# A change to a kernel

A Trainium2 kernel in raw Bass. Each change is traced through the code before it is run; then its result is given, and at the end why.

## The inputs

From the reference program:

~~~python
kernel_name = 'mk_gnn_resnorm_d4_gnn_r32_1f9c45'
~~~

The reference program's inputs, by name, type and shape:

~~~text
x: float32 [3125, 32]
src: int32 [53125]
dst: int32 [53125]
edge_attr_10: float32 [53125, 10]
edge_attr_3: float32 [53125, 3]
edge_attr_32: float32 [53125, 32]
edge_weight: float32 [53125]
L0_gnn_W1a: float32 [32, 128]
L0_gnn_b1a: float32 [128]
L0_gnn_W2a: float32 [128, 32]
L0_gnn_b2a: float32 [32]
L0_gnn_W1b: float32 [32, 128]
L0_gnn_b1b: float32 [128]
L0_gnn_W2b: float32 [128, 32]
L0_gnn_b2b: float32 [32]
L1_gnn_W1: float32 [10, 16]
L1_gnn_W2: float32 [16, 896]
L3_gnn_W_gat: float32 [32, 256]
L3_gnn_att_src: float32 [8, 32]
L3_gnn_att_dst: float32 [8, 32]
L3_gnn_bias_gat: float32 [32]
L3_gnn_w1: float32 [32, 128]
L3_gnn_b1: float32 [128]
L3_gnn_w2: float32 [128, 32]
L3_gnn_b2: float32 [32]
L3_gnn_g1: float32 [32]
L3_gnn_be1: float32 [32]
L3_gnn_g2: float32 [32]
L3_gnn_be2: float32 [32]
~~~

## The kernel

This version passes the check below. Parts that the changes do not touch are left out, as marked.

~~~python
from contextlib import ExitStack
import numpy as np
import concourse.bass as bass
from concourse import mybir
ALU = mybir.AluOpType
ACT = mybir.ActivationFunctionType
F32 = mybir.dt.float32
BF16 = mybir.dt.bfloat16
I32 = mybir.dt.int32
AX = mybir.AxisListType
N, E, D = 3125, 53125, 32
HID = 128
HEADS = 8
P = 128
TILES = 8
GROUP = P * TILES
QUAD = 4
NG = -(-E // GROUP)
NGL = NG + 2
NITER = NG // 2
NB = -(-(N + 1 + P) // P)
NT = NB * P
# ... lines 23 to 29 left out
HID_SCALE = 2.0 ** 0.5 / 10.0 ** 0.5 / 16.0 ** 0.5
# ... lines 31 to 34 left out
        self.nc, self.ctx, self.ins = nc, ctx, ins
        self.layer_sems = []
    def sem(self, name):
        self.layer_sems.append(self.nc.alloc_semaphore(name))
        return self.layer_sems[-1]
# ... lines 40 to 43 left out
    def sems(self, name, n):
        return [self.sem(f"{name}{i}") for i in range(n)]
    def sb(self, name, shape, dt=F32, ctx=None):
        return (ctx or self.ctx).enter_context(self.nc.sbuf_tensor(name, shape, dt))
    def ps(self, name, ctx, shape=(P, 512), dt=F32):
        return ctx.enter_context(self.nc.psum_tensor(name, list(shape), dt))
    def dram(self, name, shape, dt=F32):
        return self.nc.dram_tensor(name, shape, dt, kind="Internal")
# ... lines 52 to 94 left out
def rows_of(table):
    return table[:, :].rearrange("(j p) w -> p j w", p=P)
def blank(tile, w):
    return over(tile[:, 0:w].unsqueeze(1), [P, NB, w])
def over(ap, shape):
    return ap.to_broadcast(shape)
# ... lines 101 to 104 left out
    def step(eng, ins):
        count[0] += 1
        ins.then_inc(sem, 1)
        eng.wait_ge(sem, count[0])
    return step
def in_parts(dve, step, x, parts, rest):
    step(dve, dve.tensor_copy(parts[:, :, 0, :], x))
    step(dve, dve.tensor_tensor(rest[:, 0], x, parts[:, :, 0, :], ALU.subtract))
# ... lines 113 to 118 stand in the diff
    step(dve, dve.tensor_scalar(st[:, 0, :], st[:, 0, :], -1.0 / D, None, ALU.mult))
# ... lines 120 to 129 left out
def setup(k, t):
    nc, ins = k.nc, k.ins
    loaded, sq_ready, sqrt_done, dve_step = (
        k.sem("setup_loaded"), k.sem("norm2_ready"), k.sem("norm_ready"), k.sem("setup_dve"))
    with ExitStack() as ctx:
        sq = k.sb("sq", [P, NGL * TILES, 3], F32, ctx)
        n2 = k.sb("n2", [P, NGL * TILES], F32, ctx)
# ... lines 137 to 164 left out
def windows(k, t):
    nc, ins = k.nc, k.ins
    loaded, spans_ready, stored, dve_step = k.sem("win_loaded"), k.sem("win_spans"), k.sem("win_stored"), k.sem("win_dve")
    ends_d = k.dram("win_ends_d", [NGL, 2])
    with ExitStack() as ctx:
# ... lines 170 to 179 left out
        def _(sp):
            sp.dma_start(nodes[:], ins["dst_idx"].rearrange("(g n) -> g n", n=GROUP)).then_inc(loaded, 16)
            sp.dma_start(dst[:], ins["dst_idx"].rearrange("(g p u) -> p g u", p=P, u=TILES)).then_inc(loaded, 16)
            sp.dma_start(t.iota[:], ins["iota"].partition_broadcast(P)).then_inc(loaded, 16)
# ... lines 184 to 189 left out
        def _(dve):
# ... lines 191 to 201 left out
            step(dve, dve.tensor_copy(t.base[:], lo))
# ... lines 203 to 208 stand in the diff
    loaded = k.sem(f"{tag}_loaded")
    hid_done, relu_done = k.sems(f"{tag}_hid", n), k.sems(f"{tag}_relu", n)
    out_done, add_done = k.sems(f"{tag}_out", n), k.sems(f"{tag}_add", n)
    with ExitStack() as ctx:
# ... lines 213 to 221 left out
        xT = k.sb(f"{tag}_xT", [D, NT], F32, ctx) if xT_ap is None else xT_ap
# ... lines 223 to 275 left out
    nc, ins = k.nc, k.ins
    loaded, tick, sp_tick = k.sems("l0_loaded", 2), k.sem("l0_tick"), k.sem("l0_sp_tick")
    gathered, mul_done, mm_done = k.sems("l0_gathered", 4), k.sems("l0_mul", 4), k.sems("l0_mm", 4)
    rows_ready, rows_free = k.sems("l0_rows", 4), k.sems("l0_rows_free", 4)
    sig_done, eq_done = k.sems("l0_sig", 2), k.sems("l0_eq", 2)
    added = {"dst": k.sem("l0_added_dst"), "src": k.sem("l0_added_src")}
    dve_step, filled = k.sem("l0_dve"), k.sem("l0_filled")
    LOADS = 5
# ... lines 284 to 286 left out
    row = {s: [k.sb(f"l0_{s}_row{b}", [P, GROUP], I32, ctx) for b in range(2)] for s in ("dst", "src")}
    eq = {s: [k.sb(f"l0_{s}_eq{b}", [P, TILES, P], F32, ctx) for b in range(2)] for s in ("dst", "src")}
    to = {s: [k.sb(f"l0_{s}_to{b}", [P, TILES], I32, ctx) for b in range(2)] for s in ("dst", "src")}
    before = k.sb("l0_before", [P, TILES, P], F32, ctx)
# ... lines 291 to 294 left out
    rows = [k.sb(f"l0_rows{q}", [P, 2, QUAD, 2 * D], F32, ctx) for q in range(4)]
# ... lines 296 to 372 left out
                def step(ins_):
                    count[0] += 1
                    ins_.then_inc(dve_step, 1)
                    dve.wait_ge(dve_step, i * (2 * EQ_STEPS) + (b * EQ_STEPS + count[0]))
# ... lines 377 to 432 left out
    nc, ins = k.nc, k.ins
    loaded, tick, sp_tick = k.sems("w0_loaded", 2), k.sem("w0_tick"), k.sem("w0_sp_tick")
    gathered, used, at_done, eq_done, of_done = (
        k.sems("w0_gathered", 2), k.sems("w0_used", 2), k.sem("w0_at"), k.sem("w0_eq"), k.sem("w0_of"))
    fetched, sig_done, mul_done, mm_done = k.sem("w0_fetched"), k.sem("w0_sig"), k.sem("w0_mul"), k.sem("w0_mm")
    hid_done, relu_done = k.sem("w0_hid"), k.sem("w0_relu")
    rows_ready, rows_free, dve_step = k.sem("w0_rows"), k.sem("w0_rows_free"), k.sem("w0_dve")
    wts, added_dst, added_src = k.sem("w0_wts"), k.sem("w0_added_dst"), k.sems("w0_added_src", 2)
    LOADS = 6
# ... lines 442 to 449 left out
    at, of, eq = ([k.sb(f"w0_{name}{b}", [P, TILES, P], F32, ctx) for b in range(2)] for name in ("at", "of", "eq"))
    to = [k.sb(f"w0_to{b}", [P, TILES], I32, ctx) for b in range(2)]
    before = k.sb("w0_before", [P, TILES, P], F32, ctx)
# ... lines 453 to 536 left out
                def step(ins_):
                    count[0] += 1
                    ins_.then_inc(dve_step, 1)
                    dve.wait_ge(dve_step, g * STEPS + count[0])
# ... lines 541 to 616 left out
    loaded, var_ready, std_ready, dve_step, stored, done = (
        k.sem("l0n_loaded"), k.sem("l0n_var"), k.sem("l0n_std"), k.sem("l0n_dve"), k.sem("l0n_stored"), k.sem("l0n_done"))
# ... lines 619 to 673 left out
def l1_edges_general(k, t, ctx):
    nc, ins = k.nc, k.ins
    loaded, tick, sp_tick = k.sems("l1_loaded", 2), k.sem("l1_tick"), k.sem("l1_sp_tick")
    wts, wts_done = k.sem("l1_weights"), k.sem("l1_weights_done")
    gathered, dots_done, comps_done = k.sems("l1_gathered", 4), k.sems("l1_dots", 4), k.sems("l1_comps", 4)
    turned, hid_done, turn_copied, relu_done = k.sem("l1_turned"), k.sem("l1_hid"), k.sem("l1_turn_copied"), k.sem("l1_relu")
# ... lines 680 to 686 stand in the diff
    Q_STEPS = 4
    idx = {s: [k.sb(f"l1_{s}_idx{b}", [P, TILES], I32, ctx) for b in range(2)] for s in ("dst", "src")}
    row = [k.sb(f"l1_row{b}", [P, GROUP], I32, ctx) for b in range(2)]
    emb = [k.sb(f"l1_emb{b}", [10, GROUP], F32, ctx) for b in range(2)]
    eq = [k.sb(f"l1_eq{b}", [P, TILES, P], F32, ctx) for b in range(2)]
    to = [k.sb(f"l1_to{b}", [P, TILES], I32, ctx) for b in range(2)]
# ... lines 693 to 706 left out
    rows = [k.sb(f"l1_rows{q}", [P, QUAD, D], F32, ctx) for q in range(4)]
    p_turn, p_hid, p_sum = (k.ps(f"l1_p{n}", ctx) for n in ("turn", "hid", "sum"))
# ... lines 709 to 715 left out
    def _(sp):
        def load(g, b):
            for s in ("src", "dst"):
                sp.dma_start(idx[s][b][:], idx_d[s][g]).then_inc(loaded[b], 16)
            sp.dma_start(row[b][:], row_d[g].partition_broadcast(P)).then_inc(loaded[b], 16)
# ... lines 721 to 727 left out
        with sp.Fori(0, NITER) as i:
            for b in range(2):
                sp.wait_ge(gathered[2 * b], (i + 1) * (32 * QUAD))
                sp.wait_ge(gathered[2 * b + 1], (i + 1) * (32 * QUAD))
                sp.wait_ge(eq_done[b], i + 1)
# ... lines 733 to 739 left out
    def _(pool):
        def gather(q, u):
            b, c = q // 2, QUAD * (q % 2) + u
            for s, at in (("src", 0), ("dst", 1)):
                pool.indirect_dma_start(
                    out=xg[q][:, u, at, :], out_offset=None, in_=t.x1[:],
                    in_offset=bass.IndirectOffsetOnAxis(ap=idx[s][b][:, c:c + 1], axis=0)).then_inc(gathered[q], 16)
# ... lines 747 to 756 stand in the diff
                gather(q, u)
        with pool.Fori(0, NITER) as i:
            for q in range(4):
# ... lines 760 to 764 left out
                for u in range(QUAD):
# ... lines 766 to 779 stand in the diff
    def _(dve):
        step = chained(wts_done)
# ... lines 782 to 789 left out
        def dots(q, nth, g, turns, step):
# ... lines 791 to 794 left out
            for s in range(2):
                ins_ = dve.tensor_tensor(pr[:, :, s, :, :], xg[q][:, :, s, 8:D].rearrange("p t (u i) -> p t u i", i=3),
# ... lines 797 to 801 left out
        def first_step(ins_):
            first[0] += 1
            ins_.then_inc(dve_step, 1)
            dve.wait_ge(dve_step, first[0])
        dots(0, 0, 0, 32 * QUAD, first_step)
        with dve.Fori(0, NITER) as i:
            for q in range(4):
                b, half, c = q // 2, q % 2, QUAD * (q % 2)
                g = i * 2 + b
                count = [1]
                def step(ins_):
                    count[0] += 1
                    ins_.then_inc(dve_step, 1)
                    dve.wait_ge(dve_step, i * (4 * Q_STEPS) + (q * Q_STEPS + count[0]))
# ... lines 816 to 892 left out
    def _(pe):
# ... lines 894 to 896 left out
        def turn(q, nth, feat_turn):
# ... lines 898 to 918 left out
        with pe.Fori(0, NITER) as i:
            for q in range(4):
# ... lines 921 to 934 left out
                pe.wait_ge(rows_ready[(q - 1) % 4], i + (1 if q == 0 else 2))
# ... lines 936 to 940 left out
def l1_edges_windows(k, t, ctx):
    nc, ins = k.nc, k.ins
    loaded, tick, sp_tick = k.sems("w1_loaded", 2), k.sem("w1_tick"), k.sem("w1_sp_tick")
    wts, wts_done = k.sem("w1_weights"), k.sem("w1_weights_done")
    gathered, dots_done, comps_done = k.sems("w1_gathered", 4), k.sems("w1_dots", 4), k.sems("w1_comps", 4)
    at_done, of_done, fetched, placed = k.sem("w1_at"), k.sem("w1_of"), k.sem("w1_fetched"), k.sem("w1_placed")
# ... lines 947 to 953 stand in the diff
    Q_STEPS = 4
    idx = [k.sb(f"w1_idx{b}", [P, TILES], I32, ctx) for b in range(2)]
    row = [k.sb(f"w1_row{b}", [P, GROUP], I32, ctx) for b in range(2)]
    win = [k.sb(f"w1_win{b}", [P, 3, D], BF16, ctx) for b in range(2)]
    at = [k.sb(f"w1_at{b}", [P, TILES, P], BF16, ctx) for b in range(2)]
    of = [k.sb(f"w1_of{b}", [P, TILES, P], F32, ctx) for b in range(2)]
# ... lines 960 to 962 left out
# ... lines 963 to 968 stand in the diff
# ... lines 969 to 971 left out
    rows = [k.sb(f"w1_rows{b}", [P, D], F32, ctx) for b in range(2)]
# ... lines 973 to 981 left out
    def _(sp):
        def load(g, b):
            w = sp.value_load(t.base[0:1, bass.ds(g, 1)], min_val=0, max_val=N)
            sp.dma_start(idx[b][:], idx_d[g]).then_inc(loaded[b], 16)
            sp.dma_start(row[b][:], row_d[g].partition_broadcast(P)).then_inc(loaded[b], 16)
# ... lines 987 to 1003 left out
    def _(pool):
        def gather(q, u):
            b, c = q // 2, QUAD * (q % 2) + u
# ... lines 1007 to 1014 stand in the diff
                gather(q, u)
        with pool.Fori(0, NITER) as i:
            for q in range(4):
# ... lines 1018 to 1024 left out
                if q % 2 == 1:
                    g = i * 2 + b
                    w = pool.value_load(t.base[0:1, bass.ds(g, 1)], min_val=0, max_val=N)
# ... lines 1028 to 1036 stand in the diff
    def _(dve):
        step = chained(wts_done)
# ... lines 1039 to 1042 left out
        dve.wait_ge(wts, 16 * len(parts))
# ... lines 1044 to 1053 stand in the diff
            dve.wait_ge(gathered[q], turns)
            dve.wait_ge(placed, n_placed)
            nv = t.nvec[:, g, :].rearrange("p (u i) -> p u i", i=3)[:, c:c + QUAD, :]
            for s in range(2):
                ins_ = dve.tensor_tensor(pr[:, :, s, :, :], xg[q][:, :, s, 8:D].rearrange("p t (u i) -> p t u i", i=3),
                                         over(nv.unsqueeze(2), [P, QUAD, 8, 3]), ALU.mult)
            step(ins_)
# ... lines 1061 to 1063 left out
        def first_step(ins_):
# ... lines 1065 to 1071 stand in the diff
                b, half, c = q // 2, q % 2, QUAD * (q % 2)
                g = i * 2 + b
                count = [1]
                def step(ins_):
                    count[0] += 1
                    ins_.then_inc(dve_step, 1)
                    dve.wait_ge(dve_step, i * (4 * Q_STEPS) + (q * Q_STEPS + count[0]))
# ... lines 1079 to 1090 left out
                dots((q + 1) % 4, q + 1, i * 2 + (q + 1) // 2, (i + (2 if q == 3 else 1)) * (16 * QUAD),
# ... lines 1092 to 1106 stand in the diff
                w = over(t.wgain[:, g, c:c + QUAD].unsqueeze(2), [P, QUAD, 8])
# ... lines 1108 to 1121 left out
    def _(act):
        for q in range(4):
            act.sem_inc(comps_done[q], 1)
        act.sem_inc(rows_ready, 2)
        act.sem_inc(rows_free, 1)
# ... lines 1127 to 1135 left out
                     x[:, :, 8:D].rearrange("p a (u i) -> p a i u", i=3)).then_inc(comps_done[q], 1)
# ... lines 1137 to 1142 stand in the diff
        components(0, 0, 16 * QUAD)
        act.wait_ge(wts_done, 4)
        turn(0, 1)
        with act.Fori(0, NITER) as i:
            for q in range(4):
# ... lines 1148 to 1159 stand in the diff
    @block.tensor
    def _(pe):
        pe.sem_inc(mm_done, 2)
        pe.wait_ge(wts_done, 10)
        def fetch(q, at_turn):
            b, c = q // 2, QUAD * (q % 2)
            pe.wait_ge(at_done, at_turn)
            for u in range(QUAD):
                for part in range(3):
                    mm = pe.matmul(p_fetch[q % 2][:, u * D:(u + 1) * D], at[b][:, c + u, :], win[b][:, part, :],
                                   start=(part == 0), stop=(part == 2))
            mm.then_inc(fetched, 1)
        def turn(q, nth, feat_turn):
# ... lines 1173 to 1213 left out
def residual_nodes(k, tag, t, load, combine, out):
    nc = k.nc
    loaded, var_ready, std_ready, dve_step, stored, done = (
        k.sem(f"{tag}_loaded"), k.sem(f"{tag}_var"), k.sem(f"{tag}_std"), k.sem(f"{tag}_dve"), k.sem(f"{tag}_stored"),
        k.sem(f"{tag}_done"))
    with ExitStack() as ctx:
        sums = [k.sb(f"{tag}_s{n}", [P, NB, table.shape[1]], F32, ctx) for n, table in enumerate(load)]
        c, q, st = (k.sb(f"{tag}_c", [P, NB, D], F32, ctx), k.sb(f"{tag}_q", [P, NB, D], F32, ctx),
                    k.sb(f"{tag}_st", [P, 4, NB], F32, ctx))
        block = ctx.enter_context(nc.Block())
        @block.sync
        def _(sp):
            for tile, table in zip(sums, load):
                sp.dma_start(tile[:], rows_of(table)).then_inc(loaded, 16)
            if out is not None:
                sp.wait_ge(done, 1)
                sp.dma_start(rows_of(out), t.x[:]).then_inc(stored, 16)
                sp.wait_ge(stored, 16)
        @block.scalar
        def _(act):
            std_of(act, st, var_ready, std_ready, 1)
        @block.vector
        def _(dve):
            step = chained(dve_step)
            dve.wait_ge(loaded, 16 * len(load))
            combine(dve, step, sums)
            step(dve, dve.tensor_tensor(t.x[:], t.x[:], sums[0][:, :, 0:D], ALU.add))
            layer_norm(dve, step, t.x[:], t.x[:], c[:], q[:], st, var_ready, std_ready, 1)
            dve.sem_inc(done, 1)
def l2_edges_general(k, t, ctx):
    nc, ins = k.nc, k.ins
    loaded, tick, sp_tick = k.sems("l2_loaded", 2), k.sem("l2_tick"), k.sem("l2_sp_tick")
    gathered, mul_done, mm_done = k.sems("l2_gathered", 4), k.sems("l2_mul", 4), k.sems("l2_mm", 4)
    rows_ready, rows_free, eq_done = k.sems("l2_rows", 4), k.sems("l2_rows_free", 4), k.sems("l2_eq", 2)
    added, filled = k.sems("l2_added", 2), k.sem("l2_filled")
    LOADS = 3
    W = D + 1
    idx = {s: [k.sb(f"l2_{s}_idx{b}", [P, TILES], I32, ctx) for b in range(2)] for s in ("dst", "src")}
    row = [k.sb(f"l2_row{b}", [P, GROUP], I32, ctx) for b in range(2)]
    eq = [k.sb(f"l2_eq{b}", [P, TILES, P], F32, ctx) for b in range(2)]
    to = [k.sb(f"l2_to{b}", [P, TILES], I32, ctx) for b in range(2)]
    xg = [k.sb(f"l2_xg{q}", [P, QUAD, D], F32, ctx) for q in range(4)]
    msg = [k.sb(f"l2_msg{q}", [P, QUAD, W], F32, ctx) for q in range(4)]
    rows = [k.sb(f"l2_rows{q}", [P, QUAD, W], F32, ctx) for q in range(4)]
# ... lines 1258 to 1363 left out
    nc, ins = k.nc, k.ins
    loaded, tick, sp_tick = k.sems("w2_loaded", 2), k.sem("w2_tick"), k.sem("w2_sp_tick")
    at_done, eq_done, fetched, mul_done, mm_done = (
        k.sem("w2_at"), k.sem("w2_eq"), k.sem("w2_fetched"), k.sem("w2_mul"), k.sem("w2_mm"))
    rows_ready, rows_free, added = k.sem("w2_rows"), k.sem("w2_rows_free"), k.sems("w2_added", 4)
    LOADS = 4
    TABLES = 4
    W = D + 1
# ... lines 1372 to 1375 left out
    at, eq = ([k.sb(f"w2_{name}{b}", [P, TILES, P], F32, ctx) for b in range(2)] for name in ("at", "eq"))
    to = [k.sb(f"w2_to{b}", [P, TILES], I32, ctx) for b in range(2)]
    msg = [k.sb(f"w2_msg{b}", [P, TILES, W], F32, ctx) for b in range(2)]
    rows = [k.sb(f"w2_rows{b}", [P, TILES, W], F32, ctx) for b in range(2)]
# ... lines 1380 to 1497 left out
    nc, ins = k.nc, k.ins
    picked = k.sem("l3s_picked")
    loaded, dve_step, mm_done, copied, stored, done = (
        k.sem("l3s_loaded"), k.sem("l3s_dve"), k.sem("l3s_mm"), k.sem("l3s_copied"), k.sem("l3s_stored"), k.sem("l3s_done"))
# ... lines 1502 to 1550 left out
    nc, ins = k.nc, k.ins
    loaded, tick, sp_tick = k.sems("l3m_loaded", 2), k.sem("l3m_tick"), k.sem("l3m_sp_tick")
    gathered, kept, spread = k.sems("l3m_gathered", 4), k.sems("l3m_kept", 4), k.sems("l3m_spread", 4)
    read, put = k.sem("l3m_read"), k.sems("l3m_put", QUAD)
    eq_done, diag_done, mm_done, red_done, new_done = (
        k.sems("l3m_eq", 2), k.sem("l3m_diag"), k.sem("l3m_mm"), k.sem("l3m_red"), k.sem("l3m_new"))
    consts, dve_step = k.sem("l3m_consts"), k.sem("l3m_step")
    LOADS = 3
    W = D + HEADS
    idx = {s: [k.sb(f"l3m_{s}_idx{b}", [P, TILES], I32, ctx) for b in range(2)] for s in ("dst", "src")}
    row = [k.sb(f"l3m_row{b}", [P, GROUP], I32, ctx) for b in range(2)]
    neq = [k.sb(f"l3m_neq{b}", [P, TILES, P], BF16, ctx) for b in range(2)]
    to = [k.sb(f"l3m_to{b}", [P, TILES], I32, ctx) for b in range(2)]
# ... lines 1564 to 1634 left out
        step = chained(consts)
# ... lines 1636 to 1697 left out
def l3_max_windows(k, t, ctx):
    nc, ins = k.nc, k.ins
    loaded, tick, sp_tick, w_tick = k.sems("m_loaded", 2), k.sem("m_tick"), k.sem("m_sp_tick"), k.sem("m_w_tick")
    gathered, kept, split_done = k.sems("m_gathered", 2), k.sems("m_kept", 2), k.sems("m_split", 2)
    neq_done, turned, copied, mm_done, red_done = (
        k.sem("m_neq"), k.sem("m_turned"), k.sem("m_copied"), k.sem("m_mm"), k.sem("m_red"))
# ... lines 1704 to 1755 left out
    def _(pool):
        def gather(b):
            for u in range(TILES):
                pool.indirect_dma_start(
                    out=xg[b][:, u, :], out_offset=None, in_=t.x3[:],
                    in_offset=bass.IndirectOffsetOnAxis(ap=idx[b][:, u:u + 1], axis=0)).then_inc(gathered[b], 16)
# ... lines 1762 to 1774 left out
    def _(dve):
        step = chained(consts)
        dve.wait_ge(filled, 16 * (QUAD + 1))
# ... lines 1778 to 1784 left out
        def prepare(g, b, turn, count):
            def step(ins_):
                count[0] += 1
                ins_.then_inc(dve_step, 1)
                dve.wait_ge(dve_step, g * STEPS + count[0])
            a, pt = xg[b][:, :, D:W], parts[b]
            dve.wait_ge(gathered[b], turn * (16 * TILES))
            step(dve.tensor_copy(pt[:, :, 0, :], a))
            step(dve.tensor_tensor(rest[:, 0], a, pt[:, :, 0, :], ALU.subtract))
# ... lines 1794 to 1802 stand in the diff
                g = i * 2 + b
# ... lines 1804 to 1810 left out
                dve.wait_ge(read, (g + 1) * 16)
# ... lines 1812 to 1817 stand in the diff
        with act.Fori(0, NITER) as i:
            for b in range(2):
# ... lines 1820 to 1825 stand in the diff
    def _(pe):
        pe.wait_ge(consts, 6)
        pe.sem_inc(red_done, 2)
        def turn(b, nth):
# ... lines 1830 to 1833 left out
        turn(0, 1)
        with pe.Fori(0, NITER) as i:
            for b in range(2):
                g = i * 2 + b
                pe.wait_ge(copied, g + 1)
                pe.wait_ge(neq_done, g + 1)
                for h in range(HEADS):
                    if h == 5:
                        turn(1 - b, i + (b + 1))
# ... lines 1843 to 1851 left out
def l3_bounds(k, t, a_all, self_w):
# ... lines 1853 to 1855 left out
    with ExitStack() as ctx:
# ... lines 1857 to 1862 left out
        def _(sp):
            for u in range(QUAD):
                sp.dma_start(mx[u][:], rows_of(t.l3_max[u])).then_inc(loaded, 16)
            sp.wait_ge(done, 1)
            sp.dma_start(rows_of(t.l3_dm), dm[:]).then_inc(stored, 16)
            sp.dma_start(rows_of(t.l3_dm_parts), dm_parts[:].rearrange("p j a d -> p j (a d)")).then_inc(stored, 16)
# ... lines 1869 to 1892 left out
def l3_edges_general(k, t, ctx):
    nc, ins = k.nc, k.ins
    loaded, tick, sp_tick = k.sems("l3_loaded", 2), k.sem("l3_tick"), k.sem("l3_sp_tick")
# ... lines 1896 to 1902 stand in the diff
    idx = [k.sb(f"l3_idx{b}", [P, TILES], I32, ctx) for b in range(2)]
    row = [k.sb(f"l3_row{b}", [P, GROUP], I32, ctx) for b in range(2)]
    eq = [k.sb(f"l3_eq{b}", [P, TILES, P], F32, ctx) for b in range(2)]
    to = [k.sb(f"l3_to{b}", [P, TILES], I32, ctx) for b in range(2)]
# ... lines 1907 to 1909 left out
    msg = [k.sb(f"l3_msg{n}", [P, QUAD, W], F32, ctx) for n in range(2)]
    rows = [k.sb(f"l3_rows{q}", [P, QUAD, W], F32, ctx) for q in range(4)]
# ... lines 1912 to 1916 left out
    def _(sp):
        def load(g, b):
            sp.dma_start(idx[b][:], idx_d[g]).then_inc(loaded[b], 16)
            sp.dma_start(row[b][:], row_d[g].partition_broadcast(P)).then_inc(loaded[b], 16)
        load(0, 0)
        load(1, 1)
        with sp.Fori(0, NITER) as i:
            for b in range(2):
                sp.wait_ge(gathered[2 * b], (i + 1) * (16 * QUAD))
                sp.wait_ge(gathered[2 * b + 1], (i + 1) * (16 * QUAD))
                sp.wait_ge(eq_done[b], i + 1)
# ... lines 1928 to 1932 left out
    def _(pool):
        def gather(q, u):
            c = QUAD * (q % 2) + u
# ... lines 1936 to 1943 stand in the diff
                gather(q, u)
        with pool.Fori(0, NITER) as i:
            for q in range(4):
# ... lines 1947 to 1950 left out
                for u in range(QUAD):
# ... lines 1952 to 1968 stand in the diff
    def _(dve):
# ... lines 1970 to 1972 left out
        with dve.Fori(0, NITER) as i:
            for q in range(4):
                b = q // 2
                count = [0]
                def step(ins_):
                    count[0] += 1
                    ins_.then_inc(dve_step, 1)
                    dve.wait_ge(dve_step, i * (4 * 3) + (q * 3 + count[0]))
# ... lines 1981 to 1986 left out
                if q % 2 == 0:
                    dve.wait_ge(loaded[b], (i + 1) * (16 * LOADS))
                    dve.wait_ge(mm_done[2 * b + 1], i + 1)
                    dve.wait_ge(rows_free[2 * b + 1], i + 1)
                    dve.tensor_copy(to[b][:], t.to_dst[:, i * 2 + b, :])
                    dve.tensor_tensor(eq[b][:], row[b][:].rearrange("p (e u) -> p u e", u=TILES),
                                      over(idx[b][:].unsqueeze(2), [P, TILES, P]), ALU.is_equal).then_inc(eq_done[b], 1)
# ... lines 1994 to 1997 left out
                for u in range(QUAD):
                    ins_ = dve.tensor_tensor(m[:, u, 0:HEADS * D].rearrange("p (h d) -> p h d", d=D),
                                             over(x[:, u, 0:D].unsqueeze(1), [P, HEADS, D]),
                                             over(ea[:, u, :].unsqueeze(2), [P, HEADS, D]), ALU.mult)
                ins_.then_inc(msg_done, 1)
    @block.scalar
    def _(act):
        for q in range(4):
            act.sem_inc(rows_ready[q], 1)
        for q in range(3):
            act.sem_inc(rows_free[q], 1)
        with act.Fori(0, NITER) as i:
            for q in range(4):
# ... lines 2011 to 2014 left out
                act.wait_ge(rows_free[q], i + 1)
                act.copy(rows[q][:], ps[q % 2][:, :, 0:W]).then_inc(rows_ready[q], 1)
    @block.tensor
    def _(pe):
        for q in range(4):
            pe.sem_inc(mm_done[q], 1)
        with pe.Fori(0, NITER) as i:
            for q in range(4):
                pe.wait_ge(msg_done, i * 4 + (q + 2))
                pe.wait_ge(rows_ready[(q - 2) % 4], i + (1 if q < 2 else 2))
                for u in range(QUAD):
                    mm = pe.matmul(ps[q % 2][:, u, 0:W], eq[q // 2][:, QUAD * (q % 2) + u, :],
# ... lines 2027 to 2029 left out
def l3_edges_windows(k, t, ctx):
    nc, ins = k.nc, k.ins
# ... lines 2032 to 2039 stand in the diff
    row = [k.sb(f"w3_row{b}", [P, GROUP], I32, ctx) for b in range(2)]
# ... lines 2041 to 2046 stand in the diff
    p_dm = [k.ps(f"w3_p_dm{b}", ctx) for b in range(2)]
# ... lines 2048 to 2051 left out
    def _(sp):
        def load(g, b):
            w = sp.value_load(t.base[0:1, bass.ds(g, 1)], min_val=0, max_val=N)
            sp.dma_start(win[b][:].rearrange("p a d -> p (a d)"), t.l3_dm_parts[bass.ds(w, P), :]).then_inc(loaded[b], 16)
            sp.dma_start(row[b][:], row_d[g].partition_broadcast(P)).then_inc(loaded[b], 16)
# ... lines 2057 to 2063 left out
        for b in range(2):
# ... lines 2065 to 2072 stand in the diff
                w = pool.value_load(t.base[0:1, bass.ds(g, 1)], min_val=0, max_val=N)
# ... lines 2074 to 2093 stand in the diff
                g = i * 2 + b
                count = [0]
                def step(ins_):
                    count[0] += 1
                    ins_.then_inc(dve_step, 1)
                    dve.wait_ge(dve_step, g * STEPS + count[0])
                x = t.x_edge[:, bass.ds(g * TILES, TILES), :]
                dm = p_dm[b][:, 0:TILES * 2 * HEADS].rearrange("p (u a) -> p u a", u=TILES)
                dve.wait_ge(fetched, g + 1)
# ... lines 2103 to 2109 stand in the diff
                    ins_ = dve.tensor_tensor(m[:, :, h * D:(h + 1) * D], x[:, :, 0:D],
                                             over(m[:, :, HEADS * D + h:HEADS * D + h + 1], [P, TILES, D]), ALU.mult)
                ins_.then_inc(msg_done, 1)
                dve.wait_ge(mm_done, g + 1)
                match_of(g + 1, 1 - b)
    @block.scalar
    def _(act):
        act.sem_inc(rows_ready, 2)
        act.sem_inc(rows_free, 1)
        def weights(g, b):
            act.wait_ge(al_done, g + 1)
            act.activation(msg[b][:, :, HEADS * D:W], al[:], ACT.Exp).then_inc(exp_done, 1)
        def sums(g, b):
# ... lines 2123 to 2133 stand in the diff
    @block.tensor
    def _(pe):
        pe.sem_inc(mm_done, 1)
        def fetch(b, nth):
            pe.wait_ge(at_done, nth)
            for u in range(TILES):
                for part in range(3):
                    mm = pe.matmul(p_dm[b][:, u * 2 * HEADS:(u + 1) * 2 * HEADS], at[b][:, u, :], win[b][:, part, :],
# ... lines 2142 to 2144 left out
        with pe.Fori(0, NITER) as i:
            for b in range(2):
                g = i * 2 + b
                fetch(1 - b, g + 2)
                pe.wait_ge(of_done, g + 1)
                pe.wait_ge(msg_done, g + 1)
                pe.wait_ge(rows_ready, g + 1)
                for u in range(TILES):
                    mm = pe.matmul(p_sum[b][:, 0:W], of[b][:, u, :], msg[b][:, u, :],
# ... lines 2154 to 2156 left out
def l3_attend(k, t, h, self_w):
# ... lines 2158 to 2163 left out
    with ExitStack() as ctx:
# ... lines 2165 to 2169 left out
        c, q, st = (k.sb("l3a_c", [P, NB, D], F32, ctx), k.sb("l3a_q", [P, NB, D], F32, ctx),
# ... lines 2171 to 2181 stand in the diff
            for n, name in enumerate(("bias_gat", "g1", "be1")):
                sp.dma_start(vecs[:, n, :], ins[f"L3_{name}"].partition_broadcast(P)).then_inc(loaded, 16)
        @block.vector
# ... lines 2185 to 2191 stand in the diff
                step(dve, dve.tensor_tensor(a[1][:, :, hd * D:(hd + 1) * D], t.x[:],
# ... lines 2193 to 2270 left out
def l3(k, t, out):
# ... lines 2272 to 2278 stand in the diff
        t.x_edge = k.sb("x_edge", [P, NG * TILES, D + HEADS], F32, ctx)
        with ExitStack() as c0:
            a_all = k.sb("a_all", [P, NB, 2 * HEADS], F32, c0)
            with ExitStack() as c1:
                xT = k.sb("l3_xT", [D, NT], F32, c1)
# ... lines 2284 to 2290 left out
    with ExitStack() as ctx:
        h, ff = k.sb("l3_h", [P, NB, D], F32, ctx), k.sb("l3_ff", [P, NB, D], F32, ctx)
        l3_attend(k, t, h, self_w)
        xT = k.sb("l3_hT", [D, NT], F32, ctx)
# ... lines 2295 to 2299 left out
def program(nc, ins, out, upto=99):
    with ExitStack() as ctx:
# ... lines 2302 to 2305 left out
        t.zero, t.lowest = k.sb("zero", [P, 264]), k.sb("lowest", [P, HEADS])
        t.x = k.sb("x", [P, NB, D])
        t.nvec = k.sb("nvec", [P, NGL, TILES * 3])
        t.wgt, t.wgain = k.sb("wgt", [P, NGL, TILES]), k.sb("wgain", [P, NGL, TILES])
        t.to_dst, t.to_src = k.sb("to_dst", [P, NG, TILES], I32), k.sb("to_src", [P, NG, TILES], I32)
        t.h2, t.x1, t.x2, t.x3 = (k.dram("t_h2", [NT, D]), k.dram("t_x1", [NT, D]), k.dram("t_x2", [NT, D]),
# ... lines 2312 to 2322 stand in the diff
        t.hid = k.sb("hid", [P, NG * TILES, MUL], F32, hid_ctx)
# ... lines 2324 to 2331 left out
# ... lines 2332 to 2339 stand in the diff
            either(k, t, l2_edges_windows, l2_edges_general)
            def laplacian(dve, step, sums):
                a, b = sums[0:2]
                for other in sums[1:]:
# ... lines 2344 to 2346 left out
            residual_nodes(k, "l2n", t, t.l2_src, laplacian, None)
# ... lines 2348 to 2358 left out
def layouts(inputs):
# ... lines 2360 to 2368 left out
    out = {
# ... lines 2370 to 2374 left out
        "iota": np.arange(P, dtype=np.int32), "pick": np.tile(np.eye(HEADS, dtype=np.float32), (3, 1)),
# ... lines 2376 to 2395 left out
~~~

## The check

Each version is built for the chip and then run in the instruction-level simulator with its race detector on. The run must end, and the outputs must be finite and agree with the reference within bounds. A version can fail by a data race, a semaphore race, a deadlock, NaN or inf, wrong values, a read of memory that it has not written, or a refusal by the build. The simulator fills memory that was never written with NaN and refuses most reads of bytes that still belong to an earlier tile.

## Change 1, to the kernel above

~~~diff
--- before.py
+++ after.py
@@ -113,6 +113,16 @@
     step(dve, dve.tensor_copy(parts[:, :, 1, :], rest[:, 0]))
     step(dve, dve.tensor_tensor(rest[:, 1], rest[:, 0], parts[:, :, 1, :], ALU.subtract))
     step(dve, dve.tensor_copy(parts[:, :, 2, :], rest[:, 1]))
+def act_match_at(act, t, at, row, g, off, step):
+    step(act.activation(off[:].rearrange("p u e -> p (u e)"), row[:], ACT.Square, bias=t.node_neg[:, bass.ds(g, 1)]))
+    return act.activation(at[:].rearrange("p u e -> p e u"), off[:].rearrange("p u e -> p (u e)").rearrange(
+        "p (e u) -> p e u", u=TILES), ACT.Relu, bias=1.0, scale=-1.0)
+def act_match_of(act, t, of, g, off, step):
+    for u in range(TILES):
+        ins = act.activation(off[:, u, :], t.iota_f[:], ACT.Square,
+                             bias=t.rel_neg[:, bass.ds(g, 1), u:u + 1].rearrange("p g u -> p (g u)"))
+    step(ins)
+    return act.activation(of[:], off[:], ACT.Relu, bias=1.0, scale=-1.0)
 def layer_norm(dve, step, x, out, c, q, st, var_ready, std_ready, n):
     full = [P, NB, D]
     step(dve, dve.tensor_reduce(st[:, 0, :], x, AX.X, ALU.add))
@@ -203,6 +213,9 @@
             step(dve, dve.tensor_scalar(part[:], t.spill[:], -float(SPILL), None, ALU.add))
             step(dve, dve.tensor_scalar(t.node[:], lo, part[:, 0:1], None, ALU.add))
             step(dve, dve.tensor_tensor(t.rel[:], dst[:], over(lo.unsqueeze(2), [P, NGL, TILES]), ALU.subtract))
+            step(dve, dve.tensor_scalar(t.node_neg[:], t.node[:], -1.0, None, ALU.mult))
+            step(dve, dve.tensor_scalar(t.rel_neg[:], t.rel[:], -1.0, None, ALU.mult))
+            step(dve, dve.tensor_copy(t.iota_f[:], t.iota[:]))
 def mlp(k, tag, xT_name, xT_ap, nets, prepare=None):
     nc = k.nc
     n = len(nets)
@@ -680,7 +693,7 @@
     g_done, prod_done, sum_done = k.sem("l1_g"), k.sem("l1_prod"), k.sem("l1_sum")
     tanh_done, msg_done = k.sem("l1_tanh"), k.sem("l1_msg")
     mm_done, rows_ready, rows_free = k.sems("l1_mm", 4), k.sems("l1_rows", 4), k.sems("l1_rows_free", 4)
-    eq_done, added, dve_step = k.sems("l1_eq", 2), k.sems("l1_added", 2), k.sem("l1_dve")
+    eq_done, added, dve_step = k.sems("l1_eq", 2), k.sem("l1_added"), k.sem("l1_dve")
     LOADS = 4
     M = 6
     HALF = M * MOUT * MUL // 2
@@ -747,10 +760,9 @@
         def add(q, u):
             b, c = q // 2, QUAD * (q % 2) + u
             pool.indirect_dma_start(
-                out=t.l1_dst[u % 2][:], out_offset=bass.IndirectOffsetOnAxis(ap=to[b][:, c:c + 1], axis=0),
-                in_=rows[q][:, u, :], in_offset=None, compute_op=ALU.add).then_inc(added[u % 2], 16)
-        for n in range(2):
-            pool.dma_start(rows_of(t.l1_dst[n]), blank(t.zero, D)).then_inc(added[n], 16)
+                out=t.l1_dst[:], out_offset=bass.IndirectOffsetOnAxis(ap=to[b][:, c:c + 1], axis=0),
+                in_=rows[q][:, u, :], in_offset=None, compute_op=ALU.add).then_inc(added, 16)
+        pool.dma_start(rows_of(t.l1_dst), blank(t.zero, D)).then_inc(added, 16)
         pool.wait_ge(loaded[0], 16 * LOADS)
         for q in range(2):
             for u in range(QUAD):
@@ -766,14 +778,13 @@
                     gather(ahead, u)
                 pool.wait_ge(rows_ready[q], i + 2)
                 for u in range(QUAD):
-                    pool.wait_ge(added[u % 2], (i * (2 * QUAD) + (q * (QUAD // 2) + u // 2 + 1)) * 16)
-                    if u == 1:
+                    pool.wait_ge(added, (i * (4 * QUAD) + (q * QUAD + u + 1)) * 16)
+                    if u == 0:
                         pool.sem_inc(rows_free[(q - 1) % 4], 1)
                     else:
                         waited(pool, tick)
                     add(q, u)
-        for n in range(2):
-            pool.wait_ge(added[n], 16 * (NG * TILES // 2 + 1))
+        pool.wait_ge(added, 16 * (NG * TILES + 1))
         for q in range(2):
             pool.wait_ge(gathered[q], 32 * QUAD * (NITER + 1))
     @block.vector
@@ -947,7 +958,8 @@
     turned, turn_copied, g_done, prod_done, sum_done = (
         k.sem("w1_turned"), k.sem("w1_turn_copied"), k.sem("w1_g"), k.sem("w1_prod"), k.sem("w1_sum"))
     tanh_done, msg_done, mm_done, dve_step = k.sem("w1_tanh"), k.sem("w1_msg"), k.sem("w1_mm"), k.sem("w1_dve")
-    rows_ready, rows_free, added, filled = k.sem("w1_rows"), k.sem("w1_rows_free"), k.sem("w1_added"), k.sem("w1_filled")
+    act_step = k.sem("w1_act")
+    rows_ready, rows_free, added = k.sem("w1_rows"), k.sem("w1_rows_free"), k.sem("w1_added")
     LOADS = 3
     M = 6
     HALF = M * MOUT * MUL // 2
@@ -963,6 +975,7 @@
     pr = k.sb("w1_pr", [P, QUAD, 2, 8, 3], F32, ctx)
     feat = [k.sb(f"w1_feat{i}", [P, QUAD, 2, 40], F32, ctx) for i in range(2)]
     featT = [k.sb(f"w1_featT{i}", [P, QUAD * P], F32, ctx) for i in range(2)]
+    off = k.sb("w1_off", [P, TILES, P], F32, ctx)
     prod = [k.sb(f"w1_prod{i}", [P, 2, HALF // MUL, MUL], F32, ctx) for i in range(QUAD)]
     out = [k.sb(f"w1_out{i}", [P, QUAD, M, MOUT], F32, ctx) for i in range(2)]
     th = [k.sb(f"w1_th{i}", [P, QUAD, 2 * MOUT], F32, ctx) for i in range(2)]
@@ -1007,8 +1020,7 @@
             pool.indirect_dma_start(
                 out=xg[q][:, u, 0, :], out_offset=None, in_=t.x1[:],
                 in_offset=bass.IndirectOffsetOnAxis(ap=idx[b][:, c:c + 1], axis=0)).then_inc(gathered[q], 16)
-        pool.dma_start(rows_of(t.l1_dst[0]), blank(t.zero, D)).then_inc(added, 16)
-        pool.dma_start(rows_of(t.l1_dst[1]), blank(t.zero, D)).then_inc(filled, 16)
+        pool.dma_start(rows_of(t.l1_dst), blank(t.zero, D)).then_inc(added, 16)
         pool.wait_ge(loaded[0], 16 * LOADS)
         for q in range(2):
             for u in range(QUAD):
@@ -1028,9 +1040,8 @@
                     pool.wait_ge(rows_ready, g + 3)
                     pool.wait_ge(added, (g + 1) * 16)
                     pool.sem_inc(rows_free, 1)
-                    pool.dma_start(t.l1_dst[0][bass.ds(w, P), :], rows[b][:], accum_op=ALU.add).then_inc(added, 16)
+                    pool.dma_start(t.l1_dst[bass.ds(w, P), :], rows[b][:], accum_op=ALU.add).then_inc(added, 16)
         pool.wait_ge(added, 16 * (NG + 1))
-        pool.wait_ge(filled, 16)
         for q in range(2):
             pool.wait_ge(gathered[q], 16 * QUAD * (NITER + 1))
     @block.vector
@@ -1044,10 +1055,6 @@
         l1_weight_scales(dve, step, wa, wb, M)
         for q in range(4):
             dve.sem_inc(dots_done[q], 1)
-        def match_at(g, b, turn):
-            dve.wait_ge(loaded[b], turn * (16 * LOADS))
-            dve.tensor_tensor(at[b][:], row[b][:].rearrange("p (e u) -> p u e", u=TILES),
-                              over(t.node[:, bass.ds(g, 1)].unsqueeze(2), [P, TILES, P]), ALU.is_equal).then_inc(at_done, 1)
         def dots(q, nth, g, turns, n_placed, step):
             b, c = q // 2, QUAD * (q % 2)
             f = feat[nth % 2][:].rearrange("p t s f -> p (t s) f")
@@ -1065,7 +1072,6 @@
             first[0] += 1
             ins_.then_inc(dve_step, 1)
             dve.wait_ge(dve_step, first[0])
-        match_at(0, 0, 1)
         dots(0, 0, 0, 16 * QUAD, 1, first_step)
         with dve.Fori(0, NITER) as i:
             for q in range(4):
@@ -1092,15 +1098,8 @@
                      i * 4 + (q + 2), step)
                 multiply(1)
                 contract(0)
-                if half == 0:
-                    match_at(g + 1, 1 - b, i + (b + 1))
                 multiply(2)
                 contract(1)
-                if half == 0:
-                    dve.wait_ge(mm_done, i * 4 + (q + 1))
-                    dve.tensor_tensor(of[b][:], over(t.iota[:].unsqueeze(1), [P, TILES, P]),
-                                      over(t.rel[:, bass.ds(g, 1), :].rearrange("p g u -> p u g"), [P, TILES, P]),
-                                      ALU.is_equal).then_inc(of_done, 1)
                 multiply(3)
                 contract(2)
                 contract(3)
@@ -1137,6 +1136,19 @@
         def turn(nth, n):
             act.wait_ge(turned, n)
             act.copy(featT[nth % 2][0:FEAT], p_turn[0:FEAT, :]).then_inc(turn_copied, 1)
+        def match_at(g, b, turn, n):
+            def step(ins_):
+                ins_.then_inc(act_step, 1)
+                act.wait_ge(act_step, n)
+            act.wait_ge(loaded[b], turn * (16 * LOADS))
+            act_match_at(act, t, at[b], row[b], g, off, step).then_inc(at_done, 1)
+        def match_of(g, b, n):
+            def step(ins_):
+                ins_.then_inc(act_step, 1)
+                act.wait_ge(act_step, n)
+            act_match_of(act, t, of[b], g, off, step).then_inc(of_done, 1)
+        match_at(0, 0, 1, 1)
+        match_of(0, 0, 2)
         place(0, 1)
         place(1, 2)
         act.wait_ge(placed, 2)
@@ -1148,12 +1160,17 @@
                 act.wait_ge(placed, i * 4 + (q + 2))
                 components((q + 1) % 4, q + 1, (i + (2 if q == 3 else 1)) * (16 * QUAD))
                 turn(q + 1, i * 4 + (q + 2))
+                g, b = i * 2 + q // 2, q // 2
+                if q % 2 == 0:
+                    match_at(g + 1, 1 - b, i + (b + 1), g * 2 + 3)
                 place((q + 2) % 4, i * 4 + (q + 3))
+                if q % 2 == 1:
+                    act.wait_ge(mm_done, i * 4 + (q + 1))
+                    match_of(g + 1, 1 - b, g * 2 + 4)
                 act.wait_ge(sum_done, i * (4 * QUAD) + (q + 1) * QUAD)
                 act.activation(th[q % 2][:], out[q % 2][:, :, 0:2, :].rearrange("p t m w -> p t (m w)"),
                                ACT.Tanh).then_inc(tanh_done, 1)
                 if q % 2 == 1:
-                    b = q // 2
                     act.wait_ge(mm_done, i * 4 + (q + 3))
                     act.wait_ge(rows_free, i * 2 + (b + 1))
                     act.copy(rows[b][:], p_sum[:, b * D:(b + 1) * D]).then_inc(rows_ready, 1)
@@ -1794,9 +1811,6 @@
             step(dve.tensor_copy(pt[:, :, 1, :], rest[:, 0]))
             step(dve.tensor_tensor(rest[:, 1], rest[:, 0], pt[:, :, 1, :], ALU.subtract))
             dve.tensor_copy(pt[:, :, 2, :], rest[:, 1]).then_inc(split_done[b], 1)
-            dve.wait_ge(loaded[b], turn * (16 * LOADS))
-            dve.tensor_tensor(neq[b][:], row[b][:].rearrange("p (e u) -> p u e", u=TILES),
-                              over(t.node[:, bass.ds(g, 1)].unsqueeze(2), [P, TILES, P]), ALU.not_equal).then_inc(neq_done, 1)
         prepare(0, 0, 1, [0])
         with dve.Fori(0, NITER) as i:
             for b in range(2):
@@ -1812,6 +1826,11 @@
                 dve.tensor_tensor(red[b][:], red[b][:], cur[b][:], ALU.max).then_inc(new_done, 1)
     @block.scalar
     def _(act):
+        def differ(g, b, turn):
+            act.wait_ge(loaded[b], turn * (16 * LOADS))
+            act.activation(neq[b][:].rearrange("p u e -> p e u"), row[b][:].rearrange("p (e u) -> p e u", u=TILES),
+                           ACT.Square, bias=t.node_neg[:, bass.ds(g, 1)]).then_inc(neq_done, 1)
+        differ(0, 0, 1)
         act.wait_ge(consts, 6)
         act.wait_ge(turned, 1)
         act.copy(aT[0][0:K], p_turn[:]).then_inc(copied, 1)
@@ -1820,6 +1839,8 @@
                 g = i * 2 + b
                 act.wait_ge(gathered[b], (i + 1) * (16 * TILES))
                 act.copy(t.x_edge[:, bass.ds(g * TILES, TILES), :], xg[b][:]).then_inc(kept[b], 1)
+                act.wait_ge(mm_done, g * HEADS + 1)
+                differ(g + 1, 1 - b, i + (b + 1))
                 act.wait_ge(turned, g + 2)
                 act.copy(aT[1 - b][0:K], p_turn[:]).then_inc(copied, 1)
     @block.tensor
@@ -1896,7 +1917,7 @@
     gathered, used, mm_done = k.sems("l3_gathered", 4), k.sems("l3_used", 4), k.sems("l3_mm", 4)
     rows_ready, rows_free, eq_done = k.sems("l3_rows", 4), k.sems("l3_rows_free", 4), k.sems("l3_eq", 2)
     exp_done, msg_done, dve_step = k.sem("l3_exp"), k.sem("l3_msg"), k.sem("l3_dve")
-    added = k.sems("l3_added", 2)
+    added = k.sem("l3_added")
     LOADS = 2
     W = HEADS * D + HEADS
     STEPS = 2
@@ -1936,8 +1957,7 @@
             pool.indirect_dma_start(
                 out=dm[q][:, u, :], out_offset=None, in_=t.l3_dm[:],
                 in_offset=bass.IndirectOffsetOnAxis(ap=idx[q // 2][:, c:c + 1], axis=0)).then_inc(gathered[q], 16)
-        for n in range(2):
-            pool.dma_start(rows_of(t.l3_dst[n]), blank(t.zero, W)).then_inc(added[n], 16)
+        pool.dma_start(rows_of(t.l3_dst), blank(t.zero, W)).then_inc(added, 16)
         pool.wait_ge(loaded[0], 16 * LOADS)
         for q in range(2):
             for u in range(QUAD):
@@ -1952,17 +1972,16 @@
                     gather(ahead, u)
                     if u == 0:
                         pool.wait_ge(rows_ready[q], i + 2)
-                    n, c = u % 2, QUAD * (q % 2) + u
-                    pool.wait_ge(added[n], (i * (2 * QUAD) + (q * (QUAD // 2) + u // 2 + 1)) * 16)
-                    if u == 1:
+                    c = QUAD * (q % 2) + u
+                    pool.wait_ge(added, (i * (4 * QUAD) + (q * QUAD + u + 1)) * 16)
+                    if u == 0:
                         pool.sem_inc(rows_free[(q - 1) % 4], 1)
                     else:
                         waited(pool, tick)
                     pool.indirect_dma_start(
-                        out=t.l3_dst[n][:], out_offset=bass.IndirectOffsetOnAxis(ap=to[q // 2][:, c:c + 1], axis=0),
-                        in_=rows[q][:, u, :], in_offset=None, compute_op=ALU.add).then_inc(added[n], 16)
-        for n in range(2):
-            pool.wait_ge(added[n], 16 * (NG * TILES // 2 + 1))
+                        out=t.l3_dst[:], out_offset=bass.IndirectOffsetOnAxis(ap=to[q // 2][:, c:c + 1], axis=0),
+                        in_=rows[q][:, u, :], in_offset=None, compute_op=ALU.add).then_inc(added, 16)
+        pool.wait_ge(added, 16 * (NG * TILES + 1))
         for q in range(2):
             pool.wait_ge(gathered[q], 16 * QUAD * (NITER + 1))
     @block.vector
@@ -2032,8 +2051,8 @@
     loaded, sp_tick = k.sems("w3_loaded", 2), k.sem("w3_sp_tick")
     at_done, of_done, fetched = k.sem("w3_at"), k.sem("w3_of"), k.sem("w3_fetched")
     al_done, exp_done, msg_done, mm_done = k.sem("w3_al"), k.sem("w3_exp"), k.sem("w3_msg"), k.sem("w3_mm")
-    rows_ready, rows_free, added, filled, dve_step = (
-        k.sem("w3_rows"), k.sem("w3_rows_free"), k.sem("w3_added"), k.sem("w3_filled"), k.sem("w3_dve"))
+    rows_ready, rows_free, added, dve_step = (
+        k.sem("w3_rows"), k.sem("w3_rows_free"), k.sem("w3_added"), k.sem("w3_dve"))
     LOADS = 2
     W = HEADS * D + HEADS
     STEPS = 2
@@ -2041,6 +2060,7 @@
     win = [k.sb(f"w3_win{b}", [P, 3, 2 * HEADS], BF16, ctx) for b in range(2)]
     at = [k.sb(f"w3_at{b}", [P, TILES, P], BF16, ctx) for b in range(2)]
     of = [k.sb(f"w3_of{b}", [P, TILES, P], F32, ctx) for b in range(2)]
+    off, act_step = k.sb("w3_off", [P, TILES, P], F32, ctx), k.sem("w3_act")
     al = k.sb("w3_al", [P, TILES, HEADS], F32, ctx)
     msg = [k.sb(f"w3_msg{b}", [P, TILES, W], F32, ctx) for b in range(2)]
     rows = [k.sb(f"w3_rows{b}", [P, W], F32, ctx) for b in range(2)]
@@ -2065,8 +2085,7 @@
             sp.wait_ge(loaded[b], 16 * LOADS * (NITER + 1))
     @block.gpsimd
     def _(pool):
-        pool.dma_start(rows_of(t.l3_dst[0]), blank(t.zero, W)).then_inc(added, 16)
-        pool.dma_start(rows_of(t.l3_dst[1]), blank(t.zero, W)).then_inc(filled, 16)
+        pool.dma_start(rows_of(t.l3_dst), blank(t.zero, W)).then_inc(added, 16)
         with pool.Fori(0, NITER) as i:
             for b in range(2):
                 g = i * 2 + b
@@ -2074,20 +2093,14 @@
                 pool.wait_ge(rows_ready, g + 3)
                 pool.wait_ge(added, (g + 1) * 16)
                 pool.sem_inc(rows_free, 1)
-                pool.dma_start(t.l3_dst[0][bass.ds(w, P), :], rows[b][:], accum_op=ALU.add).then_inc(added, 16)
+                pool.dma_start(t.l3_dst[bass.ds(w, P), :], rows[b][:], accum_op=ALU.add).then_inc(added, 16)
         pool.wait_ge(added, 16 * (NG + 1))
-        pool.wait_ge(filled, 16)
     @block.vector
     def _(dve):
-        def match_at(g, b, turn):
-            dve.wait_ge(loaded[b], turn * (16 * LOADS))
-            dve.tensor_tensor(at[b][:], row[b][:].rearrange("p (e u) -> p u e", u=TILES),
-                              over(t.node[:, bass.ds(g, 1)].unsqueeze(2), [P, TILES, P]), ALU.is_equal).then_inc(at_done, 1)
         def match_of(g, b):
             dve.tensor_tensor(of[b][:], over(t.iota[:].unsqueeze(1), [P, TILES, P]),
                               over(t.rel[:, bass.ds(g, 1), :].rearrange("p g u -> p u g"), [P, TILES, P]),
                               ALU.is_equal).then_inc(of_done, 1)
-        match_at(0, 0, 1)
         match_of(0, 0)
         with dve.Fori(0, NITER) as i:
             for b in range(2):
@@ -2103,7 +2116,6 @@
                 step(dve.tensor_tensor(al[:], x[:, :, D:D + HEADS], dm[:, :, 0:HEADS], ALU.add))
                 step(dve.scalar_tensor_tensor(out=al[:], in0=al[:], scalar=0.2, in1=al[:], op0=ALU.mult, op1=ALU.max))
                 dve.tensor_tensor(al[:], al[:], dm[:, :, HEADS:2 * HEADS], ALU.subtract).then_inc(al_done, 1)
-                match_at(g + 1, 1 - b, i + (b + 1))
                 dve.wait_ge(exp_done, g + 1)
                 m = msg[b]
                 for h in range(HEADS):
@@ -2123,11 +2135,21 @@
             act.wait_ge(mm_done, g + 2)
             act.wait_ge(rows_free, g + 1)
             act.copy(rows[b][:], p_sum[b][:, 0:W]).then_inc(rows_ready, 1)
+        def match_at(g, b, turn):
+            def step(ins_):
+                ins_.then_inc(act_step, 1)
+                act.wait_ge(act_step, g + 1)
+            act.wait_ge(loaded[b], turn * (16 * LOADS))
+            act_match_at(act, t, at[b], row[b], g, off, step).then_inc(at_done, 1)
+        match_at(0, 0, 1)
+        match_at(1, 1, 1)
         weights(0, 0)
         with act.Fori(0, NITER - 1) as i:
             for b in range(2):
+                match_at(i * 2 + (b + 2), b, i + 2)
                 weights(i * 2 + (b + 1), 1 - b)
                 sums(i * 2 + b, b)
+        match_at(NG, 0, NITER + 1)
         weights(NG - 1, 1)
         sums(NG - 2, 0)
         sums(NG - 1, 1)
@@ -2171,11 +2193,10 @@
                     k.sb("l3a_st", [P, 4, NB], F32, ctx))
         pt, po = k.ps("l3a_pt", ctx, (P, CH * 2, P)), k.ps("l3a_po", ctx)
         block = ctx.enter_context(nc.Block())
-        LOADS = 2 + HEADS + 3
+        LOADS = 1 + HEADS + 3
         @block.sync
         def _(sp):
-            for n in range(2):
-                sp.dma_start(a[n][:], rows_of(t.l3_dst[n])).then_inc(loaded, 16)
+            sp.dma_start(a[0][:], rows_of(t.l3_dst)).then_inc(loaded, 16)
             for hd in range(HEADS):
                 sp.dma_start(wg[D * (hd % 4):D * (hd % 4 + 1), hd // 4, :],
                              ins["L3_W_gat"][:, hd * D:(hd + 1) * D]).then_inc(loaded, 16)
@@ -2185,7 +2206,6 @@
         def _(dve):
             step = chained(dve_step)
             dve.wait_ge(loaded, 16 * LOADS)
-            step(dve, dve.tensor_tensor(a[0][:], a[0][:], a[1][:], ALU.add))
             den = a[0][:, :, HC:HC + HEADS]
             step(dve, dve.tensor_tensor(den, den, self_w[:], ALU.add))
             for hd in range(HEADS):
@@ -2272,7 +2292,7 @@
     t.l3_max = [k.dram(f"l3_max{u}", [NT, HEADS]) for u in range(QUAD)]
     t.l3_dm = k.dram("l3_dm", [NT, 2 * HEADS])
     t.l3_dm_parts = k.dram("l3_dm_parts", [NT, 3 * 2 * HEADS], BF16)
-    t.l3_dst = [k.dram(f"l3_dst{n}", [NT, HEADS * D + HEADS]) for n in range(2)]
+    t.l3_dst = k.dram("l3_dst", [NT, HEADS * D + HEADS])
     outer = k.ctx.enter_context(ExitStack())
     with ExitStack() as ctx:
         self_w = k.sb("self_w", [P, NB, HEADS], F32, outer)
@@ -2312,11 +2332,13 @@
                                   k.dram("t_x3", [NT, D + HEADS]))
         t.x1_parts = k.dram("t_x1_parts", [NT, 3 * D], BF16)
         t.l0_dst, t.l0_src = k.dram("l0_dst", [NT, 2 * D]), [k.dram(f"l0_src{n}", [NT, 2 * D]) for n in range(2)]
-        t.l1_dst = [k.dram(f"l1_dst{n}", [NT, D]) for n in range(2)]
+        t.l1_dst = k.dram("l1_dst", [NT, D])
         t.l2_src = [k.dram(f"l2_src{n}", [NT, D + 1]) for n in range(4)]
         t.flag = k.sb("flag", [P, 1], I32)
         t.base, t.node = k.sb("base", [P, NGL], I32), k.sb("node", [P, NGL], I32)
         t.rel, t.iota = k.sb("rel", [P, NGL, TILES], I32), k.sb("iota", [P, P], I32)
+        t.node_neg, t.rel_neg = k.sb("node_neg", [P, NGL]), k.sb("rel_neg", [P, NGL, TILES])
+        t.iota_f = k.sb("iota_f", [P, P])
         setup(k, t)
         windows(k, t)
         hid_ctx = ExitStack()
@@ -2332,8 +2354,7 @@
         k.next_layer()
         if upto > 1:
             either(k, t, l1_edges_windows, l1_edges_general)
-            residual_nodes(k, "l1n", t, t.l1_dst, lambda dve, step, sums: step(dve, dve.tensor_tensor(
-                sums[0][:], sums[0][:], sums[1][:], ALU.add)), t.x2)
+            residual_nodes(k, "l1n", t, [t.l1_dst], lambda dve, step, sums: None, t.x2)
         hid_ctx.close()
         if upto > 2:
             k.next_layer()
~~~

### Trace

1. The hunks, in order.
- Helpers `act_match_at`, `act_match_of`: Square into `off`, `step`, Relu from `off` into `at` or `of`, on ScalarE.
- `windows`: writes `t.node_neg`, `t.rel_neg`, `t.iota_f`.
- l1 general (three hunks): one `added`, one table `t.l1_dst`, new waits.
- w1: `act_step` added, `filled` dropped, `off` [128, 8, 128] fp32; VectorE `match_at` and the `of` compare move to ScalarE.
- `l3_max_windows`: `neq` moves to ScalarE as `differ`, behind a new `mm_done` wait.
- l3 general: one `added`, one `t.l3_dst`.
- w3: `filled` dropped, `off` and `act_step` added, `match_at` moves to ScalarE.
- `l3_attend`: `LOADS` is 12, only `a[0]` loaded, one add removed.
- `l3`, `program`: single tables, three new tiles, empty `combine`.

2. Constants. NG = ceil(53125/1024) = 52, NGL = 54, NITER = 26. New persistent bytes per partition are 216 + 1728 + 512 = 2456, plus 4096 for `off`. The total cannot be formed from the printed lines.

3. New names. The three tiles are each written under `step` in `windows`, before any layer. The VectorE wait on `loaded` that must cover `t.iota` is left out. The largest index used is g + 1 = 52, below 54.

4. Values. `off` is filled flat in the (e u) order of `row`, read as `p e u` and written to `at` viewed as `p e u`, so `at[p, u, e]` matches the old layout. For integer d, Relu(1 − d²) is 1 at d = 0 and 0 elsewhere, the same as `is_equal`. All operands are in SBUF; the Trainium skill, "ScalarE: Activation LUTs", allows a per-partition pointer bias and puts relu in every table set. On an int32 input or a register-offset bias the Trainium skill does not say, so a refusal stays possible.

5. Single tables, general path. The wait is `(i * (4 * QUAD) + (q * QUAD + u + 1)) * 16`. At i = q = u = 0 it is 16, the zero fill. At i = 10, q = 2, u = 1 it is 170·16: the fill and 169 earlier adds. The last is 416·16, and the final wait is 417·16 = 16·(52·8 + 1). One accumulate is in flight at a time. At u = 0 all four adds of quad q − 1 have landed, so `rows_free[(q - 1) % 4]` is sound. l3 general has the same counts.

6. Windows tables and readers. `filled` goes with its DMA and its wait. `l3_attend` issues 1 + 8 + 3 = 12 loads, equal to `LOADS`. `a[1]` is now first touched by the write `dve.tensor_tensor(a[1][:, :, hd * D:(hd + 1) * D], ...)`; its later reads are left out. `residual_nodes` waits 16·1 for one table.

7. w1 `act_step`. The targets are 1, 2, then `g * 2 + 3` at even q and `g * 2 + 4` at odd q: 3, 4 for g = 0, then 5, 6, up to 105, 106 for g = 51. One increment per call gives exactly this sequence.

8. w1 `at` against TensorE. At trip Q = 4i + q, even, `match_at(g + 1, 1 - b, ...)` overwrites the buffer of group g − 1, quads Q − 2 and Q − 1. `act.wait_ge(placed, i * 4 + (q + 2))` covers places of quads 0 to Q + 1; the body of `place` is left out. The load turn is 1 for group 1 and 27 for group 52 in buffer 0, as in the removed call.

9. w1 `of` against TensorE. At odd Q, `act.wait_ge(mm_done, i * 4 + (q + 1))` with the preset of 2 covers quads 0 to Q − 2. For Q = 3 that is quads 0 and 1, the readers of `of[0]`; for Q = 103 it reaches quad 101, the end of group 50. That line closes the overwrite. Of ScalarE, quad Q − 2 needs only work of earlier trips, such as a tanh, so no cycle shows.

10. w1 `off`, neighbours on ScalarE. The prologue runs `match_at(0, 0, 1, 1)` and then `match_of(0, 0, 2)`. The stream is: wait on `loaded[0]`, Square writes `off`, `act.wait_ge(act_step, 1)`, Relu reads all of `off` with `.then_inc(at_done, 1)`, then `act.activation(off[:, u, :], t.iota_f[:], ACT.Square, ...)` for u = 0. Does anything hold that write until the Relu has read `off`? `match_of` has no wait before its first Square, `step` comes only after the eighth, and no printed ScalarE line waits on `at_done`. The Trainium skill, "PSUM — Partial Sum Buffer", calls the ScalarE queue strict FIFO, which is an issue order; it states completion order only for matmuls. Back-to-back ACTIVATEs overlap by about 93 ns according to the ScalarE page cited in step 4. The write of `off[:, 0, :]` is therefore not ordered by any semaphore after the read of the same bytes.

11. w3 `off`. `match_at(0, 0, 1)` is followed by `match_at(1, 1, 1)`. Between the first Relu and the second Square stands only `act.wait_ge(loaded[1], 32)`, raised by DMAs that SP issues without regard to ScalarE. The same read-then-overwrite pair is open here.

12. w3 counts. Calls cover groups 0, 1, then 2 to 51 in 25 trips, then 52: 53 increments, and the last `fetch(1 - b, g + 2)` asks for 53. `act_step` waits g + 1 in sequence. `match_at(2, 0, 2)` follows `weights(0, 0)`, whose `al_done` ≥ 1 follows `dve.wait_ge(fetched, 1)`. Group 27 follows `weights(25)`, and group 52 follows `weights(50)`, so each `at[b]` overwrite comes after its fetch.

13. `differ`. `act.wait_ge(mm_done, g * HEADS + 1)` gives 1, 9, up to 409 for g = 51, at least all heads of group g − 1 for a preset of 0 or 1; the increments are left out. `neq` now holds d² in bf16 instead of 0 or 1. Its consumer and penalty constant are left out, so overflow or a changed value cannot be settled, and it lies in layer 3.

14. Weighing. The counts in steps 5 to 9 and 12 agree, and no deadlock shows. The open pair of step 10 sits in the layer 1 prologue and is present on every schedule once the windows branch runs; `either` is left out, so that branch is assumed taken. It precedes the twin in step 11 and the possible value fault in step 13. A build refusal from step 4 would come earlier but is only possible. The forecast is a data race on `w1_off`; a pass would need the detector to accept same-engine read-then-overwrite without a wait.

Verdict before the run: it fails with a data race (chance of passing: 36 in 100).

### Result

The version failed with a data race.

~~~text
RaceCondition: Single-core race (core 0)
WRITE(w1_off) without proper synchronization with prior op READ(w1_off) which is Activation instruction #240, but this WRITE is only synchronized with Activation instructions through #239.
Prior Instruction I-3383 : ACT Activation wait:S[w1_act]>=1 out=[dt.bfloat16@w1_at0_set:[[1024, 128], [1, 128], [128, 8]]] in=[dt.float32@w1_off_set:[[1024, 128], [1, 1024]], 1, -1, 0] func=ActivationFunctionType.Relu  update:S[w1_at]++1
[cut]
~~~

## Trying a fix

Step 10 found it: WRITE(w1_off) is the first Square of `match_of(0, 0, 2)`, and READ(w1_off), Activation #240, is the Relu that raises `w1_at`. `act_step` covers only #239. A completion wait after each Relu in w1 and in step 11's w3 twin would order the overwrites.

~~~diff
--- before.py
+++ after.py
@@ -1143,4 +1143,5 @@
             act.wait_ge(loaded[b], turn * (16 * LOADS))
             act_match_at(act, t, at[b], row[b], g, off, step).then_inc(at_done, 1)
+            act.wait_ge(at_done, g + 1)
         def match_of(g, b, n):
             def step(ins_):
@@ -1148,4 +1149,5 @@
                 act.wait_ge(act_step, n)
             act_match_of(act, t, of[b], g, off, step).then_inc(of_done, 1)
+            act.wait_ge(of_done, g + 1)
         match_at(0, 0, 1, 1)
         match_of(0, 0, 2)
@@ -2142,4 +2144,5 @@
             act.wait_ge(loaded[b], turn * (16 * LOADS))
             act_match_at(act, t, at[b], row[b], g, off, step).then_inc(at_done, 1)
+            act.wait_ge(at_done, g + 1)
         match_at(0, 0, 1)
         match_at(1, 1, 1)
~~~

Each helper call raises its own semaphore once, in group order, so group g ends at count g + 1. The new waits hold the next Square until the Relu has read `off`. ScalarE waits only for its own issued instruction, so no cycle can form. A preset of `at_done` or `of_done` in a left-out line would weaken the waits, but is unlikely. The larger risk is a later fault in the squared `neq` values or a left-out wait. Chance of passing: 79 in 100.

The patched version passed the check.

The run confirms that a completion wait after each Relu suffices for the check in w1 and w3; the patched version was not run on a chip. The three waits passed together, so none is proven alone. The patch cures the fault but adds more order than needed: in the loops the waits also hold ScalarE work that never touches `off`, such as `place` and `weights`; a wait directly before the next Square would hold only the write of `off` and what follows it. The absence of a preset was a guess at left-out lines.

## Why change 1 failed

The rule behind the message: a compute instruction's write over bytes that an earlier compute instruction of the same engine, here ScalarE, reads must be ordered after that reader's completion, by a wait on the reader itself or on an increment that is itself ordered after that completion, or by an explicit drain. Before the change there was no `off`; the VectorE compares wrote `at` and `of` directly.

Harm on a chip is unsettled and not run: the Trainium skill, "VectorE: DVE Perf Modes", measures stale same-engine reads after writes, which is the opposite order of accesses.

The trace in hindsight. Step 10 decided it, and it holds. The w3 pair of step 11 is open by the same reading, but the message reports only `w1_off`, and no printed run tests w3 without its wait. The message shows that the build accepted the kernel, which settles the refusal doubt of step 4, and that the windows branch assumed in step 14 runs. The patched version leaves `differ` alone and passes, which likely settles step 13 for the simulator. Steps 3, 6, 8 and 13 rested on left-out lines. The trace did not examine the loop pair in w1, the Relu of `match_of` against the first Square of the next `match_at`.

To carry over. When two helpers on one engine share a scratch tile in raw Bass, check that the first write of each call comes after an explicit drain of that engine or after a wait that covers the previous call's last reader: on the semaphore that this reader increments, or on one whose counted increment is itself ordered after the reader's completion. Do this in the prologue and in both orders inside the loop; a wait on the earlier writer does not cover the reader.
